# A change to a kernel

A Trainium2 kernel in raw Bass. Each change is traced through the code before it is run; then its result is given, and at the end why.

## The inputs

From the reference program:

~~~python
kernel_name = 'mk_xattn_ffn_d2_seqx_r8_b9f777'
~~~

The reference program's inputs, by name, type and shape:

~~~text
x: float32 [4, 256, 128]
ctx_1024: float32 [4, 256, 128]
L0_xattn_w_cq: float32 [128]
L0_xattn_b_cq: float32 []
L0_xattn_w_c: float32 [128]
L0_xattn_b_c: float32 []
L0_xattn_w_q: float32 [128]
L0_xattn_b_q: float32 []
L0_xattn_W_l: float32 [128, 512]
L0_xattn_b_l: float32 [128]
L0_ffn_Wg: float32 [128, 8]
L0_ffn_W1: float32 [8, 128, 256]
L0_ffn_W2: float32 [8, 128, 256]
L0_ffn_W3: float32 [8, 256, 128]
L1_xattn_W_q: float32 [128, 128]
L1_xattn_W_k: float32 [128, 128]
L1_xattn_W_v: float32 [128, 128]
L1_xattn_W_o: float32 [128, 128]
L1_xattn_b_o: float32 [128]
L1_ffn_kernel: bfloat16 [128, 128]
L1_ffn_input_scale: float32 [1]
L1_ffn_kernel_scale: float32 [1]
L1_ffn_bias: bfloat16 [128]
~~~

## The kernel

This version passes the check below. Parts that the changes do not touch are left out, as marked.

~~~python
import concourse.bass as bass
from concourse import mybir
from contextlib import ExitStack
P = 128
BATCH, SEQ = 4, 256
TOK = BATCH * SEQ
NT = TOK // P
TPB = SEQ // P
HALF = TOK // 2
TPH = NT // 2
E, HID = 8, 256
HB = HID // P
HALVES = ((0, TPH), (TPH, NT))
CHUNKS = ((0, TPH), (TPH, NT - TPB), (NT - TPB, NT))
UNITS = 2 * E
HEADS, HD = 16, 8
HPG = 4
G = HEADS // HPG
QUAD = 32
SHIFT_ROW = 24
EPS = 1e-5
ATT_SCALE = HD ** -0.5
C_AQ, C_AK, C_ONE, C_IOTA, C_ID = 0, 1, 2, 3, 3 + E
C_ZERO = C_IOTA
N_CONST = C_ID + P
S_WCQ, S_WQ, S_WC, S_B, S_SIN, S_SK, N_SMALL = 0, 1, 2, 3, 6, 7, 8
def build(nc, x_d, ctx_d, ctxT_d, small_d, const_d, wl_d, bl_d, wg_d, w12_d, w3_d,
# ... lines 28 to 31 left out
    ALU = mybir.AluOpType
    ACT = mybir.ActivationFunctionType
    AX = mybir.AxisListType
    stack = ExitStack()
    with stack:
        def sb(name, shape, dt=fp32):
            return stack.enter_context(nc.sbuf_tensor(name, shape, dt))
        def sem(name):
            return stack.enter_context(nc.semaphore(name))
        def plain(ap):
            return ap.bitcast(fp32)
        const = sb("const", [P, N_CONST])
        small = sb("small", [P, N_SMALL])
        ident = const[:, C_ID:C_ID + P]
# ... lines 46 to 54 left out
        WX = 2 * HID + HB * P
# ... lines 56 to 114 left out
        N_PROBS = HPG * TPB * SEQ
# ... lines 116 to 120 left out
        os_ = rest[:, 4 * SEQ:(4 + G) * SEQ].rearrange("p (g q) -> p g q", g=G)
        negm = sb("negm", [P, 2, TPB, P])
        den = sb("den", [P, TPB, G, HPG])
        ao = sb("ao", [P, TPB, P])
# ... lines 125 to 137 left out
        lone = {i: stack.enter_context(nc.psum_tensor(f"bank{i}", [P, 512], fp32)) for i in (0, 1, 2, 7)}
        pair = [stack.enter_context(nc.psum_tensor(f"banks{i}{i + 1}", [P, 1024], fp32)) for i in (3, 5)]
        bk = [lone[i] if i in lone else pair[(i - 3) // 2][:, 512 * ((i - 3) % 2):512 * ((i - 3) % 2 + 1)]
              for i in range(8)]
# ... lines 142 to 151 left out
        S = {n: sem(n) for n in names}
        block = stack.enter_context(nc.Block())
        @block.sync
        def _(sp):
# ... lines 156 to 161 left out
            def stage(e, parity, what, used):
                if used:
                    sp.wait_ge(S[used[0]], used[1])
                c0, c1 = (0, 2 * HID) if what == "w12" else (2 * HID, WX)
                src = wx[:, e:e + 1, :, c0:c1] if isinstance(e, int) else wx[:, bass.ds(e, 1), :, c0:c1]
                sp.dma_start(plain(wxs[:, parity:parity + 1, :, c0:c1]), plain(src))\
                    .then_inc(S[f"{what}_in{parity}"], 16)
            def spread(e, parity, reused):
                if reused:
                    sp.wait_ge(S["y_w"], 2 * (e - 1))
                src = rw_d[e:e + 1, :] if isinstance(e, int) else rw_d[bass.ds(e, 1), :]
                sp.dma_start(rwb[:, parity, :], src.broadcast_to([P, TOK])).then_inc(S[f"rwb{parity}"], 16)
            sp.wait_ge(S["w12_lo"], E)
            for parity in range(2):
# ... lines 176 to 195 left out
        def _(pool):
# ... lines 197 to 199 left out
            pool.wait_ge(S["v_zero"], 1)
            pool.memset(vones[:, :, :, HD:HD + 1], 1.0).then_inc(S["setup"], 1)
            def inverse_deviation(n, part, span):
                tiles = slice(*span)
                pool.wait_ge(S[f"ag{n}"], span[1])
                pool.tensor_scalar(vpe[:, tiles], mv[:, tiles, 1], EPS, None, ALU.add).then_inc(S[f"ve{n}"], 1)
                pool.wait_ge(S[f"ve{n}"], part + 1)
                pool.tensor_tensor(rstd[:, tiles], vpe[:, tiles], expo[:, tiles], ALU.pow).then_inc(S[f"rs{n}"], 1)
                pool.wait_ge(S[f"rs{n}"], part + 1)
# ... lines 209 to 227 left out
            def hidden_lo(n, p, first):
                for k in range(HB):
                    pool.wait_ge(S["hid_hi"], HB * n + k + 1)
                    if not first:
                        pool.wait_ge(S["y_ps"], n - 1)
                    pool.tensor_tensor(hids[:, p, 1, k, :], hid[:, k, :], plain(hids[:, p, 0, k, :]),
                                       ALU.subtract).then_inc(S["hid_lo"], 1)
            def accumulate(n, p, first):
                pool.wait_ge(S["y_w"], n + 1)
                cols = slice(p * HALF, (p + 1) * HALF)
                if first:
                    pool.tensor_copy(accT[:, cols], yw[:, p, :]).then_inc(S["y_acc"], 1)
                else:
                    pool.wait_ge(S["y_acc"], n - 1)
                    pool.tensor_tensor(accT[:, cols], accT[:, cols], yw[:, p, :], ALU.add)\
                        .then_inc(S["y_acc"], 1)
# ... lines 244 to 257 left out
            for h in range(2):
                inverse_deviation(3, h, HALVES[h])
            def values(b, first):
                if not first:
                    pool.wait_ge(S["pv_ps"], G * b)
                pool.wait_ge(S["v_ev"], 2)
                src = vall[:, TPB * b:TPB * (b + 1), :] if isinstance(b, int) else vall[:, bass.ds(TPB * b, TPB), :]
                pool.tensor_copy(vones[:, :, :, 0:HD], src.rearrange("p t (h d) -> p t h d", h=HEADS))\
                    .then_inc(S["v_s"], 1)
                pool.wait_ge(S["v_s"], b + 1)
            def masked_keys(m, g, first):
                pool.wait_ge(S["ks_s"], m + 1)
                if not first:
                    pool.wait_ge(S["s2_ps"], 2 * (m - 3))
                for j in range(2, HPG):
                    rows = slice(QUAD * j, QUAD * (j + 1))
                    pool.tensor_tensor(km[rows, g, j, :], ks[rows, g % 2, :],
                                       const[rows, C_ZERO:C_ZERO + 1].broadcast_to([QUAD, SEQ]), ALU.add).then_inc(S["km_pool"], 1)
                    pool.wait_ge(S["km_pool"], 2 * m + j - 1)
            def pool_batch(b, first, last):
                for g in range(G):
                    if not (last and g >= 2):
                        masked_keys(G * b + g + 2, (g + 2) % G, first and g < 2)
                    if g == 0 and not first:
                        values(b, False)
            for m in range(2):
                masked_keys(m, m, True)
            values(0, True)
            pool_batch(0, True, False)
            with pool.Fori(1, BATCH - 1) as b:
                pool_batch(b, False, False)
            pool_batch(BATCH - 1, False, True)
            for c, span in enumerate(CHUNKS):
                inverse_deviation(4, c, span)
        @block.scalar
        def _(act):
            act.dma_start(const[:, :], const_d).then_inc(S["ld_par"], 16)
# ... lines 295 to 300 left out
            act.wait_ge(S["ld_par"], 80)
            act.copy(ident16[:, :], ident).then_inc(S["ident16_s"], 1)
            for h in range(2):
                cols = slice(h * HALF, (h + 1) * HALF)
# ... lines 305 to 308 left out
            def w12_hi(*experts):
                act.wait_ge(S["ld_w"], 32)
                for e in experts:
                    act.copy(w12[:, e, 0, :], w12raw[:, e, :]).then_inc(S["w12_hi"], 1)
            def row_exp(b):
                act.wait_ge(S["row_max"], b // 2 + 1)
                c0 = (b % 2) * SEQ
                act.activation(brow[:, b * SEQ:(b + 1) * SEQ], bk[b // 2][0:1, c0:c0 + SEQ], ACT.Exp,
                               bias=bnmax[:, b:b + 1], accum_out=bden[:, b:b + 1]).then_inc(S["row_exp"], 1)
            def turned(b):
                act.wait_ge(S["aT_ps"], b + 1)
                act.copy(attT[:, b, :, :], bk[2 + b][:, :]).then_inc(S["aT_ev"], 1)
# ... lines 321 to 352 left out
            def hidden(n, p, first, second):
                for k in range(HB):
                    act.wait_ge(S["uv_ps"], HB * n + k + 1)
                    if not first:
                        act.wait_ge(S["gate_s"], HB * (n - 1) + k + 1)
                    act.activation(tanhs[:, k, :], bk[2 * k][:, :], ACT.Tanh, scale=0.5).then_inc(S["tanh_s"], 1)
                for k in range(HB):
                    act.wait_ge(S["hid_s"], HB * n + k + 1)
                    if not (first or second):
                        act.wait_ge(S["y_ps"], n - 1)
                    act.copy(hids[:, p, 0, k, :], hid[:, k, :]).then_inc(S["hid_hi"], 1)
# ... lines 364 to 378 left out
            for h in range(2):
                act.wait_ge(S["x3T_ps"], h + 1)
                act.copy(xT[:, 0, h * HALF:(h + 1) * HALF], bk[h][:, :]).then_inc(S["x3T_hi"], 1)
            def proj_hi(m, first):
                act.wait_ge(S["proj_ps"], m + 1)
                if not first:
                    act.wait_ge(S["ks_s"], m)
                act.copy(hiQ.bitcast(r32), bk[0][:, 0:SEQ]).then_inc(S["q_hi"], 1)
                act.activation(hiK.bitcast(r32), bk[0][:, SEQ:2 * SEQ], ACT.Identity,
                               bias=const[:, C_ONE:C_ONE + 1]).then_inc(S["k_hi"], 1)
            def masked_keys(m, g, first):
                act.wait_ge(S["ks_s"], m + 1)
                if not first:
                    act.wait_ge(S["s2_ps"], 2 * (m - 3))
                for j in range(2):
                    rows = slice(QUAD * j, QUAD * (j + 1))
                    ins = act.copy(km[rows, g, j, :], ks[rows, g % 2, :])
                ins.then_inc(S["km_act"], 1)
            def exps(m, g, r, first):
                act.wait_ge(S["s2_ps"], 2 * m + r + 1)
                if not first:
                    act.wait_ge(S["pv_ps"], m - 1)
                act.activation(probs[:, g % 2, 2 * r:2 * r + 2, :, :].rearrange("p h k q -> p (h k q)"), pair[r][:, :],
                               ACT.Exp, scale=ATT_SCALE).then_inc(S["p_s"], 1)
            def o_copy(m, g):
                act.wait_ge(S["pv_ps"], m + 1)
                act.copy(os_[:, g, :], bk[7][:, SEQ:2 * SEQ]).then_inc(S["o_ev"], 1)
            def act_batch(b, first, last):
                for g in range(G):
                    m = G * b + g
                    ahead = not (last and g >= 2)
                    if ahead:
                        masked_keys(m + 2, (g + 2) % G, first and g < 2)
                    exps(m, g, 0, first and g < 2)
                    if g == 2 and not first:
                        act.wait_ge(S["aoT_ps"], b)
                        act.copy(aoT[:, :], bk[7][:, 0:SEQ]).then_inc(S["aoT_ev"], 1)
                    late = g == 1 and not first
                    if not (last and g >= 1) and not late:
                        proj_hi(m + 3, False)
                    exps(m, g, 1, first and g < 2)
                    if not (first and g == 0):
                        o_copy(m - 1, (g - 1) % G)
                    if not (last and g >= 1) and late:
                        proj_hi(m + 3, False)
            act.wait_ge(S["km_zero"], 1)
            proj_hi(0, True)
            masked_keys(0, 0, True)
            proj_hi(1, False)
            masked_keys(1, 1, True)
            proj_hi(2, False)
            act_batch(0, True, False)
            with act.Fori(1, BATCH - 1) as b:
                act_batch(b, False, False)
            act_batch(BATCH - 1, False, True)
            def chunk_v(c):
                cols = slice(CHUNKS[c][0] * P, CHUNKS[c][1] * P)
                act.wait_ge(S["ln4"], CHUNKS[c][1])
                act.activation(fv[:, cols], f16[:, cols], ACT.Copy, scale=rs[:, 0:1]).then_inc(S["fv_s"], 1)
            def chunk_overflow(c):
                cols = slice(CHUNKS[c][0] * P, CHUNKS[c][1] * P)
                act.wait_ge(S["q_s"], c + 2)
                act.activation(fovf[:, cols], fq[:, cols], ACT.Copy, scale=144.0).then_inc(S["ovf_s"], 1)
            def chunk_turned(c):
                cols = slice(CHUNKS[c][0] * P, CHUNKS[c][1] * P)
                n = (CHUNKS[c][1] - CHUNKS[c][0]) * P // 2
                act.wait_ge(S["fT_ps"], c + 1)
                act.copy(xqT[:, cols], bk[1 + c % 2][:, 0:n].bitcast(bf16)).then_inc(S["fT_ev"], 1)
            def chunk_scaled(c):
                cols = slice(CHUNKS[c][0] * P, CHUNKS[c][1] * P)
                act.wait_ge(S["f_ps"], c + 1)
                act.activation(yb[:, cols], bk[3 + c][:, 0:(CHUNKS[c][1] - CHUNKS[c][0]) * P], ACT.Copy,
                               scale=rs[:, 2:3]).then_inc(S["y_s"], 1)
            o_copy(G * BATCH - 1, G - 1)
            act.wait_ge(S["rs_s"], 2)
            act.activation(kv, fk[:, :], ACT.Copy, scale=rs[:, 1:2]).then_inc(S["fv_s"], 1)
            act.wait_ge(S["q_s"], 1)
            act.activation(kovf[:, :], kr, ACT.Copy, scale=144.0).then_inc(S["ovf_s"], 1)
            chunk_v(0)
            chunk_v(1)
            chunk_overflow(0)
            chunk_overflow(1)
            act.wait_ge(S["aoT_ps"], BATCH)
            act.copy(aoT[:, :], bk[7][:, 0:SEQ]).then_inc(S["aoT_ev"], 1)
            chunk_turned(0)
            chunk_turned(1)
# ... lines 465 to 471 left out
        def _(dve):
            def moments(n, span, ready):
                if n > 1 and span[0] == 0:
                    dve.wait_ge(S[f"ln{n - 1}"], NT)
                for t in range(*span):
                    ready(t)
                    dve.bn_stats(stats[:, t, :], xs[:, t, :]).then_inc(S[f"st{n}"], 1)
                for t in range(*span):
                    dve.wait_ge(S[f"st{n}"], t + 1)
                    dve.bn_aggr(mv[:, t, :], stats[:, t, :]).then_inc(S[f"ag{n}"], 1)
            def scaled(n, part, span, out=xn):
                dve.wait_ge(S[f"ag{n}"], span[1])
                dve.wait_ge(S[f"rs{n}"], part + 1)
                for t in range(*span):
                    dve.tensor_scalar(out[:, t, :], xs[:, t, :], mv[:, t, 0:1], rstd[:, t:t + 1],
                                      ALU.subtract, ALU.mult).then_inc(S[f"ln{n}"], 1)
            def norm(n, ready):
                for h in range(2):
                    moments(n, HALVES[h], ready)
                for h in range(2):
                    scaled(n, h, HALVES[h])
            dve.wait_ge(S["ld_x"], 16)
            norm(1, lambda t: None)
            dve.wait_ge(S["ln1"], NT)
            dve.wait_ge(S["ld_par"], 80)
            dve.tensor_tensor(xs[:, :, :], xs[:, :, :], bl[:, :].unsqueeze(1).broadcast_to([P, NT, P]),
                              ALU.add).then_inc(S["bl_added"], 1)
            dve.tensor_tensor(bsum[:, 0:1], small[:, S_B:S_B + 1], small[:, S_B + 1:S_B + 2], ALU.add)\
# ... lines 500 to 503 left out
            def normed(b):
                for t in range(TPB * b, TPB * (b + 1)):
                    dve.wait_ge(S["s_exp"], t + 1)
                    dve.reciprocal(rinv[:, t:t + 1], rsum[:, t:t + 1]).then_inc(S["s_rinv"], 1)
                    dve.wait_ge(S["s_rinv"], t + 1)
                    dve.tensor_scalar(att[:, t, :], att[:, t, :], rinv[:, t:t + 1], None, ALU.mult)\
                        .then_inc(S["s_norm"], 1)
            for b in range(BATCH):
# ... lines 512 to 526 left out
            dve.wait_ge(S["row_exp"], BATCH)
            dve.reciprocal(bden[:, BATCH:2 * BATCH], bden[:, 0:BATCH]).then_inc(S["row_inv"], 1)
            dve.wait_ge(S["wg_hi"], 1)
            dve.tensor_tensor(wgs[:, 1, :], wg[:, :], plain(wgs[:, 0, :]), ALU.subtract).then_inc(S["wg_lo"], 1)
            dve.wait_ge(S["q2c_ev"], 1)
            for b in range(BATCH):
                dve.scalar_tensor_tensor(w14[:, b, :], wl[:, 3, :], q2c[:, b:b + 1], wl[:, 0, :], ALU.mult, ALU.add)\
                    .then_inc(S["w14_s"], 1)
            for h in range(2):
                cols = slice(h * HALF, (h + 1) * HALF)
                dve.wait_ge(S["c2q_ev"], h + 1)
                dve.tensor_tensor(ccT[:, cols], c2qT[:, cols], cT[:, cols], ALU.mult).then_inc(S["cc_ev"], 1)
            dve.wait_ge(S["bl_added"], 1)
            for h in range(2):
# ... lines 541 to 552 left out
            def routing():
# ... lines 554 to 566 left out
                dve.wait_ge(S["gap_exp"], 1)
                dve.tensor_scalar(gap[:, 2, :], gap[:, 1, :], 1.0, 2.0, ALU.add, ALU.mult).then_inc(S["route_s"], 1)
                dve.wait_ge(S["route_s"], 2)
                dve.reciprocal(gap[:, 2, :], gap[:, 2, :]).then_inc(S["route_s"], 1)
                dve.wait_ge(S["route_s"], 3)
                dve.tensor_tensor(gap[:, 3, :], gap[:, 1, :], gap[:, 2, :], ALU.mult).then_inc(S["route_s"], 1)
                iota = const[:, C_IOTA:C_IOTA + E].unsqueeze(1).broadcast_to([P, NT, E])
                for r in range(2):
                    dve.wait_ge(S["route_s"], 4)
                    dve.tensor_tensor(route[:, r, :, :], iota, topf[:, :, r:r + 1].broadcast_to([P, NT, E]),
                                      ALU.is_equal).then_inc(S["route_s"], 1)
                for r in range(2):
                    dve.wait_ge(S["route_s"], 5 + r)
                    dve.tensor_tensor(route[:, r, :, :], route[:, r, :, :],
                                      gap[:, 2 + r, :].unsqueeze(2).broadcast_to([P, NT, E]), ALU.mult)\
                        .then_inc(S["route_s"], 1)
                dve.wait_ge(S["route_s"], 8)
                dve.tensor_tensor(rw[:, :, :], route[:, 0, :, :], route[:, 1, :, :], ALU.add).then_inc(S["route_s"], 1)
            def hidden(n, first):
                for k in range(HB):
                    dve.wait_ge(S["tanh_s"], HB * n + k + 1)
                    if not first:
                        dve.wait_ge(S["hid_s"], HB * (n - 1) + k + 1)
                    dve.scalar_tensor_tensor(gated[:, k, :], tanhs[:, k, :], 1.0, bk[2 * k][:, :],
                                             ALU.add, ALU.mult).then_inc(S["gate_s"], 1)
                    dve.wait_ge(S["gate_s"], HB * n + k + 1)
                    if not first:
                        dve.wait_ge(S["hid_lo"], HB * (n - 1) + k + 1)
                    dve.tensor_tensor(hid[:, k, :], gated[:, k, :], bk[2 * k + 1][:, :], ALU.mult)\
                        .then_inc(S["hid_s"], 1)
            def weigh(n, parity, pair, h, first):
                dve.wait_ge(S["y_ps"], n + 1)
                cols = slice(h * HALF, (h + 1) * HALF)
                dve.wait_ge(S[f"rwb{parity}"], 16 * pair + 16)
                if not first:
                    dve.wait_ge(S["y_acc"], n - 1)
                dve.tensor_tensor(yw[:, h, :], bk[4 + h][:, :], rwb[:, parity, cols], ALU.mult)\
                    .then_inc(S["y_w"], 1)
            routing()
# ... lines 606 to 630 left out
            dve.wait_ge(S["ld_att"], 7 * 16)
            dve.tensor_tensor(xs[:, :, :], xs[:, :, :], bo[:, :].unsqueeze(1).broadcast_to([P, NT, P]),
                              ALU.add).then_inc(S["bo_added"], 1)
            def stack_queries(m, g, first):
                dve.wait_ge(S["q_hi"], m + 1)
                dve.wait_ge(S["k_hi"], m + 1)
                if not first:
                    dve.wait_ge(S["s1_ps"], 4 * (m - 3))
                    dve.wait_ge(S["qa_s"], m - 3)
                dve.scalar_tensor_tensor(qs[:, g, :], hiQ, const[:, C_AQ:C_AQ + 1],
                                         bk[0][:, 0:SEQ], ALU.mult, ALU.add).then_inc(S["qs_s"], 1)
            def stack_keys(m, g, first):
                dve.wait_ge(S["k_hi"], m + 1)
                if not first or g >= 2:
                    dve.wait_ge(S["km_act"], m - 1)
                    dve.wait_ge(S["km_pool"], 2 * (m - 1))
                dve.scalar_tensor_tensor(ks[:, g % 2, :], hiK, const[:, C_AK:C_AK + 1],
                                         bk[0][:, SEQ:2 * SEQ], ALU.mult, ALU.add).then_inc(S["ks_s"], 1)
            def maxima(m, g, pieces, first):
                for r in pieces:
                    dve.wait_ge(S["s1_ps"], 4 * m + r + 1)
                    if not first:
                        dve.wait_ge(S["mT_ps"], m - 1)
                    c0 = SHIFT_ROW + 2 * QUAD * (r % 2)
                    dve.tensor_reduce(negm[:, g % 2, r // 2, c0:c0 + QUAD + 1:QUAD],
                                      bk[1 + r % 2][:, :].rearrange("p (h k) -> p h k", h=2),
                                      AX.X, ALU.max, negate=True).then_inc(S["s1_max"], 1)
            def shifted(m, g, first):
                dve.wait_ge(S["mT_ps"], m + 1)
                dve.wait_ge(S["qs_s"], m + 1)
                if not first:
                    dve.wait_ge(S["s2_ps"], 2 * (m - 3))
                dve.tensor_tensor(qa[:, g, :], bk[2][:, 0:SEQ], plain(qs[:, g, :]), ALU.add).then_inc(S["qa_s"], 1)
            def normalise(b):
                for t in range(TPB):
                    bank = bk[7] if t == 0 else bk[0]
                    heads = bank[:, :].rearrange("p (g h r) -> p g h r", g=G, h=HPG)
                    dve.wait_ge(S["oT_ps"], 2 * b + t + 1)
                    dve.reciprocal(den[:, t, :, :].unsqueeze(3), heads[:, :, :, HD:HD + 1]).then_inc(S["den_s"], 1)
                    dve.wait_ge(S["den_s"], 2 * b + t + 1)
                    dve.tensor_tensor(ao[:, t, :].rearrange("p (g h d) -> p g h d", g=G, h=HPG),
                                      heads[:, :, :, 0:HD], den[:, t, :, :].unsqueeze(3).broadcast_to([P, G, HPG, HD]),
                                      ALU.mult).then_inc(S["ao_s"], 1)
            def add_attention(b, tiles):
                dve.wait_ge(S["wo_ps"], b + 1)
                dve.tensor_tensor(xs[:, tiles, :], xs[:, tiles, :],
                                  bk[7][:, 0:SEQ].rearrange("p (t d) -> p t d", t=TPB), ALU.add)\
                    .then_inc(S["x3_s"], 1)
            def dve_batch(b, first, last):
                for g in range(G):
                    m = G * b + g
                    more = not (last and g == G - 1)
                    ahead = not (last and g >= 2)
                    if more:
                        maxima(m + 1, (g + 1) % G, (0,), first and g == 0)
                    if ahead:
                        stack_queries(m + 2, (g + 2) % G, first and g < 2)
                    shifted(m, g, first)
                    if ahead:
                        stack_keys(m + 2, (g + 2) % G, first and g < 2)
                    if more:
                        maxima(m + 1, (g + 1) % G, (1,), first and g == 0)
                    if g == 1 and not first:
                        normalise(b - 1)
                    if g == 3 and not first:
                        tiles = bass.ds(TPB * (b - 1), TPB) if not last else slice(TPB * (b - 1), TPB * b)
                        add_attention(b - 1, tiles)
                    if more:
                        maxima(m + 1, (g + 1) % G, (2, 3), first and g == 0)
            dve.wait_ge(S["bo_added"], 1)
            dve.wait_ge(S["setup"], 1)
            dve.wait_ge(S["km_zero"], 1)
            for m in range(2):
                stack_queries(m, m, True)
                stack_keys(m, m, True)
            maxima(0, 0, range(4), True)
            dve_batch(0, True, False)
            with dve.Fori(1, BATCH - 1) as b:
                dve_batch(b, False, False)
            dve_batch(BATCH - 1, False, True)
            dve.reciprocal(rs[:, 0:2], small[:, S_SIN:S_SIN + 2]).then_inc(S["rs_s"], 1)
            dve.tensor_tensor(rs[:, 2:3], small[:, S_SIN:S_SIN + 1], small[:, S_SK:S_SK + 1], ALU.mult)\
                .then_inc(S["rs_s"], 1)
            def to_e4m3(dst, v, e, q, ovf, scaled_s, step, base, q_s, ovf_s, h):
                dve.wait_ge(S[scaled_s], h + 1)
                dve.tensor_scalar(e.bitcast(i32), v.bitcast(i32), 0x7F800000, None, ALU.bitwise_and)\
                    .then_inc(S[step], 1)
                dve.wait_ge(S[step], base + 1)
                dve.tensor_scalar(e, e, 2.0 ** -6, 1.5 * 2.0 ** 20, ALU.max, ALU.mult).then_inc(S[step], 1)
                dve.wait_ge(S[step], base + 2)
                dve.tensor_tensor(q, v, e, ALU.add).then_inc(S[step], 1)
# ... lines 722 to 724 left out
                dve.wait_ge(S[ovf_s], h + 1)
                dve.scalar_tensor_tensor(dst, ovf, 0.0, q, ALU.mult, ALU.add).then_inc(S["xq_s"], 1)
            def chunk_rounded(c):
                cols = slice(CHUNKS[c][0] * P, CHUNKS[c][1] * P)
                to_e4m3(xq[:, cols], fv[:, cols], fe[:, cols], fq[:, cols], fovf[:, cols],
                        "fv_s", "f_s", 3 * (c + 1), "q_s", "ovf_s", c + 1)
            def chunk_out(c):
                cols = slice(CHUNKS[c][0] * P, CHUNKS[c][1] * P)
                tiles = slice(*CHUNKS[c])
                n = CHUNKS[c][1] - CHUNKS[c][0]
                dve.wait_ge(S["y_s"], c + 1)
                dve.tensor_tensor(yz[:, cols].rearrange("p (t d) -> p t d", t=n),
                                  yb[:, cols].rearrange("p (t d) -> p t d", t=n),
                                  fb[:, :].unsqueeze(1).broadcast_to([P, n, P]), ALU.add).then_inc(S["yz_s"], 1)
                dve.wait_ge(S["yz_s"], c + 1)
                dve.tensor_tensor(res[:, tiles, :], xs[:, tiles, :], yz[:, cols].rearrange("p (t d) -> p t d", t=n),
                                  ALU.add).then_inc(S["out_s"], 1)
            f16_tiles = f16.rearrange("p (t d) -> p t d", t=NT)
            for c in range(2):
                moments(4, CHUNKS[c], lambda t: dve.wait_ge(S["x3_s"], t // TPB + 1))
            to_e4m3(kq[:, :], kv, ke, kr, kovf[:, :], "fv_s", "f_s", 0, "q_s", "ovf_s", 0)
            for c in range(2):
                scaled(4, c, CHUNKS[c], f16_tiles)
            for c in range(2):
                chunk_rounded(c)
            normalise(BATCH - 1)
            add_attention(BATCH - 1, slice(NT - TPB, NT))
            moments(4, CHUNKS[2], lambda t: dve.wait_ge(S["x3_s"], BATCH))
            chunk_out(0)
            scaled(4, 2, CHUNKS[2], f16_tiles)
            chunk_out(1)
            chunk_rounded(2)
            chunk_out(2)
        @block.tensor
        def _(pe):
            def three(out, w, x, start, stop):
                pe.matmul(out, w[0], x[0], start=start, stop=False)
                pe.matmul(out, w[0], x[1], start=False, stop=False)
                return pe.matmul(out, w[1], x[0], start=False, stop=stop)
            def turn(ln, out, banks):
                for h in range(2):
                    for t in range(TPH):
                        pe.wait_ge(S[ln], h * TPH + t + 1)
                        ins = pe.transpose(bk[banks[h]][:, t * P:(t + 1) * P], xn[:, h * TPH + t, :], ident)
                    ins.then_inc(S[out], 1)
            pe.wait_ge(S["ld_par"], 80)
            turn("ln1", "cT_ps", (0, 1))
            pe.wait_ge(S["ld_ctx"], 32)
            def scores_of(b):
                pe.wait_ge(S["cpT_ev"], b // 2 + 1)
                for t in range(TPB):
                    tile = b * TPB + t
                    ins = pe.matmul(bk[2 + b][:, t * SEQ:(t + 1) * SEQ], cpT[:, tile * P:(tile + 1) * P],
                                    ctxT[:, b * SEQ:(b + 1) * SEQ], start=True, stop=True)
                ins.then_inc(S["s_ps"], 1)
            def attention_turned(b):
                pe.wait_ge(S["s_norm"], b * TPB + TPB)
                for t in range(TPB):
                    tile = b * TPB + t
                    for q in range(TPB):
                        ins = pe.transpose(bk[2 + b][:, q * SEQ + t * P:q * SEQ + (t + 1) * P],
                                           att[:, tile, q * P:(q + 1) * P], ident)
                ins.then_inc(S["aT_ps"], 1)
            for b in range(BATCH):
# ... lines 789 to 797 left out
            for h in range(2):
                for t in range(TPH):
                    ins = pe.matmul(bk[h][0:1, t * P:(t + 1) * P], cv[:, h * TPH + t:h * TPH + t + 1], ident,
                                    start=True, stop=True)
                ins.then_inc(S["row_ps"], 1)
# ... lines 803 to 810 left out
            def context_to_query(b):
                pe.wait_ge(S["aT_ev"], b + 1)
                for q in range(TPB):
                    ins = pe.matmul(bk[b // 2][:, (b % 2) * SEQ:(b % 2 + 1) * SEQ], ctx[:, b * TPB + q, :],
                                    attT[:, b, q, :], start=q == 0, stop=q == TPB - 1)
                if b % 2:
                    ins.then_inc(S["c2q_ps"], 1)
# ... lines 818 to 841 left out
            def logits():
                pe.wait_ge(S["wg_lo"], 1)
                for tile in range(NT):
                    cols = slice(tile * P, (tile + 1) * P)
                    ins = three(bk[7][:, tile * E:(tile + 1) * E], (xT[:, 0, cols], xT[:, 1, cols]),
                                (wgs[:, 0, :], wgs[:, 1, :]), True, True)
                ins.then_inc(S["logit_ps"], 1)
# ... lines 849 to 861 left out
            def down(n, pair, parity, h, first):
                pe.wait_ge(S[f"w3_in{parity}"], 16 * pair + 16)
                pe.wait_ge(S["hid_lo"], HB * (n + 1))
                if not first:
                    pe.wait_ge(S["y_w"], n - 1)
                for k in range(HB):
                    c0 = 2 * HID + k * P
                    ins = three(bk[4 + h][:, :], (wxs[:, parity, 0, c0:c0 + P], wxs[:, parity, 1, c0:c0 + P]),
                                (hids[:, h, 0, k, :], hids[:, h, 1, k, :]), k == 0, k == HB - 1)
                ins.then_inc(S["y_ps"], 1)
# ... lines 872 to 883 left out
            for h in range(2):
                for t in range(TPH):
                    ins = pe.transpose(bk[4 + h][0:E, t * P:(t + 1) * P], rw[:, h * TPH + t, :], ident)
                ins.then_inc(S["rwT_ps"], 1)
            up(1, 0, 0, 1, False)
# ... lines 889 to 898 left out
            for h in range(2):
                pe.wait_ge(S["y_acc"], UNITS - 1 + h)
                for t in range(TPH):
                    ins = pe.transpose(bk[6 + h][:, t * P:(t + 1) * P], accT[:, h * HALF + t * P:h * HALF + (t + 1) * P],
                                       ident)
                ins.then_inc(S["accT_ps"], 1)
            turn("ln3", "x3T_ps", (0, 1))
            def project(m, g, b, first, late):
                if not first:
                    pe.wait_ge(S["ks_s"], m)
                if late is not None:
                    pe.wait_ge(S["ao_s"], late)
                cols = slice(b * SEQ, (b + 1) * SEQ) if isinstance(b, int) else bass.ds(SEQ * b, SEQ)
                for a, src in enumerate((xT, ctxTs)):
                    ins = three(bk[0][:, a * SEQ:(a + 1) * SEQ],
                                (wqk[:, 0, a, g * P:(g + 1) * P], wqk[:, 1, a, g * P:(g + 1) * P]),
                                (src[:, 0, cols], src[:, 1, cols]), True, True)
                ins.then_inc(S["proj_ps"], 1)
            def scores(m, g, r, first):
                pe.wait_ge(S["qs_s"], m + 1)
                if r % 2 == 0:
                    pe.wait_ge(S["km_act"], m + 1)
                else:
                    pe.wait_ge(S["km_pool"], 2 * (m + 1))
                if r == 1 and not first:
                    pe.wait_ge(S["qa_s"], m)
                elif r > 1 or not first:
                    pe.wait_ge(S["s1_max"], 4 * m + r - 1)
                t, pair = r // 2, r % 2
                pe.matmul(bk[1 + r % 2][:, :], qs[:, g, t * P:(t + 1) * P],
                          km[:, g, 2 * pair:2 * pair + 2, :].rearrange("p h k -> p (h k)"),
                          start=True, stop=True).then_inc(S["s1_ps"], 1)
            def turn_maxima(m, g):
                pe.wait_ge(S["s1_max"], 4 * (m + 1))
                for t in range(TPB):
                    ins = pe.transpose(bk[2][:, t * P:(t + 1) * P], negm[:, g % 2, t, :], ident)
                ins.then_inc(S["mT_ps"], 1)
            def shifted_scores(m, g, r, first):
                pe.wait_ge(S["qa_s"], m + 1)
                if not first:
                    pe.wait_ge(S["p_s"], 2 * (m - 1) + r + 1)
                for a in range(2):
                    j = 2 * r + a
                    for t in range(TPB):
                        ins = pe.matmul(bk[3 + j][:, t * SEQ:(t + 1) * SEQ], km[:, g, j, t * P:(t + 1) * P],
                                        qa[:, g, :], start=True, stop=True)
                ins.then_inc(S["s2_ps"], 1)
            def outputs(m, g, b, r, first):
                pe.wait_ge(S["p_s"], 2 * m + r + 1)
                pe.wait_ge(S["v_s"], b + 1)
                if not first:
                    pe.wait_ge(S["o_ev"], m)
                for j in range(2 * r, 2 * r + 2):
                    for t in range(TPB):
                        ins = pe.matmul(bk[7][QUAD * j:QUAD * (j + 1), SEQ:2 * SEQ], vones[:, t, g * HPG + j, :],
                                        probs[:, g % 2, j, t, :], start=t == 0, stop=t == TPB - 1,
                                        tile_position=(0, QUAD * j))
                if r == 1:
                    ins.then_inc(S["pv_ps"], 1)
            def turn_outputs(b):
                pe.wait_ge(S["o_ev"], G * (b + 1))
                for t in range(TPB):
                    bank = bk[7] if t == 0 else bk[0]
                    for g in range(G):
                        ins = pe.transpose(bank[:, g * P:(g + 1) * P], os_[:, g, t * P:(t + 1) * P], ident)
                    ins.then_inc(S["oT_ps"], 1)
            def turn_normalised(b):
                pe.wait_ge(S["ao_s"], 2 * (b + 1))
                for t in range(TPB):
                    ins = pe.transpose(bk[7][:, t * P:(t + 1) * P], ao[:, t, :], ident)
                ins.then_inc(S["aoT_ps"], 1)
            def output_layer(b):
                pe.wait_ge(S["aoT_ev"], b + 1)
                for t in range(TPB):
                    ins = pe.matmul(bk[7][:, t * P:(t + 1) * P], aoT[:, t * P:(t + 1) * P], wo[:, :],
                                    start=True, stop=True)
                ins.then_inc(S["wo_ps"], 1)
            def pe_batch(b, first, last):
                for g in range(G):
                    m = G * b + g
                    more = not (last and g == G - 1)
                    late = not first and g > 0
                    turn_maxima(m, g)
                    if not late and not (first and g == 0):
                        outputs(m - 1, (g - 1) % G, b if g else b - 1, 0, first and g == 1)
                    if more:
                        scores(m + 1, (g + 1) % G, 1, False)
                    shifted_scores(m, g, 0, first and g == 0)
                    if late:
                        pe.wait_ge(S["o_ev"], m - 1)
                    if late and g == 1:
                        pe.wait_ge(S["ks_s"], m + 3)
                        turn_outputs(b - 1)
                    if late and g == 2:
                        turn_normalised(b - 1)
                    if late and g == 3:
                        output_layer(b - 1)
                    if more:
                        scores(m + 1, (g + 1) % G, 2, False)
                    shifted_scores(m, g, 1, first and g == 0)
                    if more:
                        scores(m + 1, (g + 1) % G, 3, False)
                    turning = late and g == 1
                    if not (last and g >= 1) and not turning:
                        project(m + 3, (g + 3) % G, b + (g + 3) // G, False, None)
                    if late and g == 1:
                        pe.wait_ge(S["ao_s"], TPB * b)
                    if late and g == 2:
                        pe.wait_ge(S["aoT_ev"], b)
                    if late and g == 3:
                        pe.wait_ge(S["x3_s"], b)
                    if late:
                        outputs(m - 1, g - 1, b, 0, False)
                    if not (first and g == 0):
                        outputs(m - 1, (g - 1) % G, b if g else b - 1, 1, first and g == 1)
                    if not (last and g >= 1) and turning:
                        project(m + 3, (g + 3) % G, b + (g + 3) // G, False, TPB * b)
                    if not (last and g >= 2):
                        scores(m + 2, (g + 2) % G, 0, False)
            pe.wait_ge(S["x3T_lo"], 2)
            pe.wait_ge(S["ctx_lo"], 1)
            pe.wait_ge(S["wqk_lo"], 1)
            project(0, 0, 0, True, None)
            project(1, 1, 0, False, None)
            for r in range(2):
                scores(0, 0, r, True)
            project(2, 2, 0, False, None)
            for r in range(2, 4):
                scores(0, 0, r, True)
            scores(1, 1, 0, False)
            pe_batch(0, True, False)
            with pe.Fori(1, BATCH - 1) as b:
                pe_batch(b, False, False)
            pe_batch(BATCH - 1, False, True)
            for r in range(2):
                outputs(G * BATCH - 1, G - 1, BATCH - 1, r, False)
            turn_outputs(BATCH - 1)
            turn_normalised(BATCH - 1)
            output_layer(BATCH - 1)
            pe.wait_ge(S["ident16_s"], 1)
            def chunk_turn(c):
                pe.wait_ge(S["xq_s"], c + 2)
                if c >= 2:
                    pe.wait_ge(S["fT_ev"], c - 1)
                for t in range(*CHUNKS[c]):
                    c0 = (t - CHUNKS[c][0]) * P // 2
                    ins = pe.transpose(bk[1 + c % 2][:, c0:c0 + P // 2].bitcast(bf16), xq[:, t * P:(t + 1) * P],
                                       ident16[:, :])
                ins.then_inc(S["fT_ps"], 1)
            def chunk_product(c):
                pe.wait_ge(S["fT_ev"], c + 1)
                for t in range(*CHUNKS[c]):
                    c0 = (t - CHUNKS[c][0]) * P
                    ins = pe.matmul(bk[3 + c][:, c0:c0 + P], xqT[:, t * P:(t + 1) * P], kq[:, :],
                                    start=True, stop=True)
                ins.then_inc(S["f_ps"], 1)
# ... lines 1055 to 1060 left out
def kernel(**inputs):
# ... lines 1062 to 1066 left out
    def rows(v):
        return np.ascontiguousarray(np.broadcast_to(v.reshape(1, -1), (P, v.size)))
    def tiles(v):
        return np.ascontiguousarray(v.reshape(NT, P, P).transpose(1, 0, 2))
    def stacked(w):
        out = np.zeros((P, G, HPG, 4, HD), w.dtype)
        out[:, :, :, 0:3, :] = w.reshape(P, G, HPG, 1, HD)
        return out.reshape(P, G * P)
    const = np.zeros((P, N_CONST), np.float32)
    row = np.arange(P) % QUAD
    const[:, C_AQ] = -1.0 * (row // HD == 1)
    const[:, C_AK] = -1.0 * (row // HD == 2) + 1.0 * (row == SHIFT_ROW)
    const[:, C_ONE] = row == SHIFT_ROW
    const[:, C_IOTA:C_IOTA + E] = np.arange(E)
# ... lines 1081 to 1096 left out
    args = [nc.dram_tensor(f"in_{k}", v.shape, mybir.dt.from_np(v.dtype), kind="ExternalInput").ap()
            for k, v in arrays.items()]
    out = nc.dram_tensor("out", (P, NT, P), mybir.dt.float32, kind="ExternalOutput").ap()
    routing = nc.dram_tensor("routing", (E, TOK), mybir.dt.float32, kind="Internal").ap()
# ... lines 1101 to 1104 left out
~~~

## The check

Each version is built for the chip and then run in the instruction-level simulator with its race detector on. The run must end, and the outputs must be finite and agree with the reference within bounds. A version can fail by a data race, a semaphore race, a deadlock, NaN or inf, wrong values, a read of memory that it has not written, or a refusal by the build. The simulator fills memory that was never written with NaN and refuses most reads of bytes that still belong to an earlier tile.

## Change 1, to the kernel above

~~~diff
--- before.py
+++ after.py
@@ -276,10 +276,10 @@
                     pool.wait_ge(S["km_pool"], 2 * m + j - 1)
             def pool_batch(b, first, last):
                 for g in range(G):
+                    if g == 1 and not first:
+                        values(b, False)
                     if not (last and g >= 2):
                         masked_keys(G * b + g + 2, (g + 2) % G, first and g < 2)
-                    if g == 0 and not first:
-                        values(b, False)
             for m in range(2):
                 masked_keys(m, m, True)
             values(0, True)
@@ -407,20 +407,17 @@
                 for g in range(G):
                     m = G * b + g
                     ahead = not (last and g >= 2)
+                    if not first or g >= 2:
+                        o_copy(m - 2, (g - 2) % G)
                     if ahead:
                         masked_keys(m + 2, (g + 2) % G, first and g < 2)
                     exps(m, g, 0, first and g < 2)
                     if g == 2 and not first:
                         act.wait_ge(S["aoT_ps"], b)
                         act.copy(aoT[:, :], bk[7][:, 0:SEQ]).then_inc(S["aoT_ev"], 1)
-                    late = g == 1 and not first
-                    if not (last and g >= 1) and not late:
+                    if not (last and g >= 1):
                         proj_hi(m + 3, False)
                     exps(m, g, 1, first and g < 2)
-                    if not (first and g == 0):
-                        o_copy(m - 1, (g - 1) % G)
-                    if not (last and g >= 1) and late:
-                        proj_hi(m + 3, False)
             act.wait_ge(S["km_zero"], 1)
             proj_hi(0, True)
             masked_keys(0, 0, True)
@@ -449,7 +446,8 @@
                 act.wait_ge(S["f_ps"], c + 1)
                 act.activation(yb[:, cols], bk[3 + c][:, 0:(CHUNKS[c][1] - CHUNKS[c][0]) * P], ACT.Copy,
                                scale=rs[:, 2:3]).then_inc(S["y_s"], 1)
-            o_copy(G * BATCH - 1, G - 1)
+            for g in range(G - 2, G):
+                o_copy(G * (BATCH - 1) + g, g)
             act.wait_ge(S["rs_s"], 2)
             act.activation(kv, fk[:, :], ACT.Copy, scale=rs[:, 1:2]).then_inc(S["fv_s"], 1)
             act.wait_ge(S["q_s"], 1)
@@ -661,16 +659,15 @@
                 if not first:
                     dve.wait_ge(S["s2_ps"], 2 * (m - 3))
                 dve.tensor_tensor(qa[:, g, :], bk[2][:, 0:SEQ], plain(qs[:, g, :]), ALU.add).then_inc(S["qa_s"], 1)
-            def normalise(b):
-                for t in range(TPB):
-                    bank = bk[7] if t == 0 else bk[0]
-                    heads = bank[:, :].rearrange("p (g h r) -> p g h r", g=G, h=HPG)
-                    dve.wait_ge(S["oT_ps"], 2 * b + t + 1)
-                    dve.reciprocal(den[:, t, :, :].unsqueeze(3), heads[:, :, :, HD:HD + 1]).then_inc(S["den_s"], 1)
-                    dve.wait_ge(S["den_s"], 2 * b + t + 1)
-                    dve.tensor_tensor(ao[:, t, :].rearrange("p (g h d) -> p g h d", g=G, h=HPG),
-                                      heads[:, :, :, 0:HD], den[:, t, :, :].unsqueeze(3).broadcast_to([P, G, HPG, HD]),
-                                      ALU.mult).then_inc(S["ao_s"], 1)
+            def normalise(b, t):
+                bank = bk[7 * t]
+                heads = bank[:, :].rearrange("p (g h r) -> p g h r", g=G, h=HPG)
+                dve.wait_ge(S["oT_ps"], 2 * b + t + 1)
+                dve.reciprocal(den[:, t, :, :].unsqueeze(3), heads[:, :, :, HD:HD + 1]).then_inc(S["den_s"], 1)
+                dve.wait_ge(S["den_s"], 2 * b + t + 1)
+                dve.tensor_tensor(ao[:, t, :].rearrange("p (g h d) -> p g h d", g=G, h=HPG),
+                                  heads[:, :, :, 0:HD], den[:, t, :, :].unsqueeze(3).broadcast_to([P, G, HPG, HD]),
+                                  ALU.mult).then_inc(S["ao_s"], 1)
             def add_attention(b, tiles):
                 dve.wait_ge(S["wo_ps"], b + 1)
                 dve.tensor_tensor(xs[:, tiles, :], xs[:, tiles, :],
@@ -690,13 +687,17 @@
                         stack_keys(m + 2, (g + 2) % G, first and g < 2)
                     if more:
                         maxima(m + 1, (g + 1) % G, (1,), first and g == 0)
+                    if more:
+                        maxima(m + 1, (g + 1) % G, (2,), first and g == 0)
                     if g == 1 and not first:
-                        normalise(b - 1)
+                        normalise(b - 1, 0)
+                    if more:
+                        maxima(m + 1, (g + 1) % G, (3,), first and g == 0)
+                    if g == 1 and not first:
+                        normalise(b - 1, 1)
                     if g == 3 and not first:
                         tiles = bass.ds(TPB * (b - 1), TPB) if not last else slice(TPB * (b - 1), TPB * b)
                         add_attention(b - 1, tiles)
-                    if more:
-                        maxima(m + 1, (g + 1) % G, (2, 3), first and g == 0)
             dve.wait_ge(S["bo_added"], 1)
             dve.wait_ge(S["setup"], 1)
             dve.wait_ge(S["km_zero"], 1)
@@ -747,7 +748,8 @@
                 scaled(4, c, CHUNKS[c], f16_tiles)
             for c in range(2):
                 chunk_rounded(c)
-            normalise(BATCH - 1)
+            for t in range(TPB):
+                normalise(BATCH - 1, t)
             add_attention(BATCH - 1, slice(NT - TPB, NT))
             moments(4, CHUNKS[2], lambda t: dve.wait_ge(S["x3_s"], BATCH))
             chunk_out(0)
@@ -943,25 +945,21 @@
                         ins = pe.matmul(bk[3 + j][:, t * SEQ:(t + 1) * SEQ], km[:, g, j, t * P:(t + 1) * P],
                                         qa[:, g, :], start=True, stop=True)
                 ins.then_inc(S["s2_ps"], 1)
-            def outputs(m, g, b, r, first):
-                pe.wait_ge(S["p_s"], 2 * m + r + 1)
+            def outputs(m, g, b, first):
+                pe.wait_ge(S["p_s"], 2 * (m + 1))
                 pe.wait_ge(S["v_s"], b + 1)
                 if not first:
                     pe.wait_ge(S["o_ev"], m)
-                for j in range(2 * r, 2 * r + 2):
+                for j in range(HPG):
                     for t in range(TPB):
                         ins = pe.matmul(bk[7][QUAD * j:QUAD * (j + 1), SEQ:2 * SEQ], vones[:, t, g * HPG + j, :],
                                         probs[:, g % 2, j, t, :], start=t == 0, stop=t == TPB - 1,
                                         tile_position=(0, QUAD * j))
-                if r == 1:
-                    ins.then_inc(S["pv_ps"], 1)
-            def turn_outputs(b):
-                pe.wait_ge(S["o_ev"], G * (b + 1))
-                for t in range(TPB):
-                    bank = bk[7] if t == 0 else bk[0]
-                    for g in range(G):
-                        ins = pe.transpose(bank[:, g * P:(g + 1) * P], os_[:, g, t * P:(t + 1) * P], ident)
-                    ins.then_inc(S["oT_ps"], 1)
+                ins.then_inc(S["pv_ps"], 1)
+            def turn_outputs(b, t):
+                for g in range(G):
+                    ins = pe.transpose(bk[7 * t][:, g * P:(g + 1) * P], os_[:, g, t * P:(t + 1) * P], ident)
+                ins.then_inc(S["oT_ps"], 1)
             def turn_normalised(b):
                 pe.wait_ge(S["ao_s"], 2 * (b + 1))
                 for t in range(TPB):
@@ -977,44 +975,38 @@
                 for g in range(G):
                     m = G * b + g
                     more = not (last and g == G - 1)
-                    late = not first and g > 0
                     turn_maxima(m, g)
-                    if not late and not (first and g == 0):
-                        outputs(m - 1, (g - 1) % G, b if g else b - 1, 0, first and g == 1)
+                    if not first or g >= 2:
+                        outputs(m - 2, (g - 2) % G, b if g >= 2 else b - 1, first and g == 2)
                     if more:
                         scores(m + 1, (g + 1) % G, 1, False)
+                        scores(m + 1, (g + 1) % G, 2, False)
+                    if g == 1 and not first:
+                        pe.wait_ge(S["o_ev"], G * b)
+                        pe.wait_ge(S["ks_s"], m + 3)
+                        turn_outputs(b - 1, 0)
                     shifted_scores(m, g, 0, first and g == 0)
-                    if late:
-                        pe.wait_ge(S["o_ev"], m - 1)
-                    if late and g == 1:
-                        pe.wait_ge(S["ks_s"], m + 3)
-                        turn_outputs(b - 1)
-                    if late and g == 2:
-                        turn_normalised(b - 1)
-                    if late and g == 3:
-                        output_layer(b - 1)
-                    if more:
-                        scores(m + 1, (g + 1) % G, 2, False)
                     shifted_scores(m, g, 1, first and g == 0)
                     if more:
                         scores(m + 1, (g + 1) % G, 3, False)
-                    turning = late and g == 1
-                    if not (last and g >= 1) and not turning:
-                        project(m + 3, (g + 3) % G, b + (g + 3) // G, False, None)
-                    if late and g == 1:
-                        pe.wait_ge(S["ao_s"], TPB * b)
-                    if late and g == 2:
-                        pe.wait_ge(S["aoT_ev"], b)
-                    if late and g == 3:
-                        pe.wait_ge(S["x3_s"], b)
-                    if late:
-                        outputs(m - 1, g - 1, b, 0, False)
-                    if not (first and g == 0):
-                        outputs(m - 1, (g - 1) % G, b if g else b - 1, 1, first and g == 1)
-                    if not (last and g >= 1) and turning:
-                        project(m + 3, (g + 3) % G, b + (g + 3) // G, False, TPB * b)
+                    if not first:
+                        pe.wait_ge(S["o_ev"], m - 1)
+                    if g == 1 and not first:
+                        turn_outputs(b - 1, 1)
+                    if g == 2 and not first:
+                        turn_normalised(b - 1)
+                    if g == 3 and not first:
+                        output_layer(b - 1)
+                    if not (last and g >= 1):
+                        project(m + 3, (g + 3) % G, b + (g + 3) // G, False, TPB * b - 1 if g == 1 and not first else None)
                     if not (last and g >= 2):
                         scores(m + 2, (g + 2) % G, 0, False)
+                    if g == 1 and not first:
+                        pe.wait_ge(S["ao_s"], TPB * b)
+                    if g == 2 and not first:
+                        pe.wait_ge(S["aoT_ev"], b)
+                    if g == 3 and not first:
+                        pe.wait_ge(S["x3_s"], b)
             pe.wait_ge(S["x3T_lo"], 2)
             pe.wait_ge(S["ctx_lo"], 1)
             pe.wait_ge(S["wqk_lo"], 1)
@@ -1030,9 +1022,11 @@
             with pe.Fori(1, BATCH - 1) as b:
                 pe_batch(b, False, False)
             pe_batch(BATCH - 1, False, True)
-            for r in range(2):
-                outputs(G * BATCH - 1, G - 1, BATCH - 1, r, False)
-            turn_outputs(BATCH - 1)
+            for g in range(G - 2, G):
+                outputs(G * (BATCH - 1) + g, g, BATCH - 1, False)
+            pe.wait_ge(S["o_ev"], G * BATCH)
+            for t in range(TPB):
+                turn_outputs(BATCH - 1, t)
             turn_normalised(BATCH - 1)
             output_layer(BATCH - 1)
             pe.wait_ge(S["ident16_s"], 1)
~~~

### Trace

1. The diff, in order.
- Pool: `values(b, False)` moves from after `masked_keys` at g=0 to before `masked_keys` at g=1 (vones, pv_ps, v_s, km_pool).
- Activation: `o_copy(m - 1)` at the end becomes `o_copy(m - 2)` at the start; `proj_hi(m + 3)` always sits between the two `exps` (os_, bk[7], bk[0], o_ev). The tail gets two o_copies.
- Vector: `normalise(b, t)` is split by t, with t=0 on bk[0] and t=1 on bk[7]; maxima 2 comes before the first half, maxima 3 between the halves (den, ao, ao_s).
- Tensor: `outputs` does all four heads, two units behind; `turn_outputs(b, t)` is split; scores 2 moves before `shifted_scores`; `project` at g=1 waits ao_s `TPB * b - 1`; the bank 7 waits move to the end of the iteration. The tail is adapted.

2. Pool. Can `values(b)` overwrite vones still in use? It waits `pv_ps` at G*b. For b=1 that is 4, meaning outputs(0..3). outputs(3) is issued at m=5 with batch index 0 (`b if g >= 2 else b - 1`), needing v_s 1. outputs(4), at m=6, needs v_s 2, which this copy gives. Does the wait block Pool in a cycle? masked_keys(6) is already done at g=0, and PE at m=5 reaches outputs(3) after turn_maxima(5), whose scores need km_pool only up to unit 5. masked_keys(7), issued after values(1), is first needed by scores(7, ...), later than outputs(3). No cycle. In the last batch, values(3) waits 12, met at m=13.

3. The probs slots. `exps(m)` waits `pv_ps` at m-1, so outputs(m-2) must have finished before slot g%2 is rewritten. With m=2 it needs pv_ps 1, given by outputs(0) at PE m=2. PE issues it after turn_maxima(2) and before shifted_scores(2). With m=5, pv_ps 4 comes from outputs(3) at m=5. The new p_s wait `2 * (m + 1)` covers both halves of the unit consumed.

4. os_ and o_ev. outputs(m) waits o_ev m, so o_copy(m-1) has emptied bk[7] cols 256:512. At b=1: o_copy(2) at Activation m=4, o_copy(3) at m=5, which makes o_ev 4, the value `pe.wait_ge(S["o_ev"], G * b)` asks for before both turns. That copy is first in iteration 5, so no later exps delays it. Is os_[0] overwritten while turned? o_copy(4) needs pv_ps 5, from outputs(4) at PE m=6, after both turn_outputs(0, t) on the PE queue; the Trainium skill states that MATMULs start and complete in program order, and a transpose is a MATMUL. The wait removed from `turn_outputs` is thus replaced.

5. Bank 0 at g=1, m=5. `turn_outputs(0, 0)` writes all 512 columns of bk[0], holding projection 7. The wait `ks_s` at m+3=8 means stack_keys(7) is done; that waited k_hi 8, follows stack_queries(7) on Vector, and k_hi follows q_hi on Activation. All readers are finished. Next writer: project(8), with late = 2*1-1 = 1. ao_s reaches 1 at the multiply of normalise(0, 0), after its reciprocal. For b=2, late=3 and the count after t=0 is 2*1+1=3. In the last batch project is absent at g>=1; the next bk[0] writer is the tail turn, after ao_s 6 was awaited at m=13.

6. Does m=5 deadlock? PE: turn_maxima(5), outputs(3), scores(6,1) waiting qa_s 6, scores(6,2) waiting s1_max 25. Vector: maxima(6,0) makes 25, stack_queries(7), shifted(5) makes qa_s 6, stack_keys(7) makes ks_s 8, then maxima 1 and 2. stack_keys(7) needs km_pool 12, units 0 to 5, done before values(1). PE then turns t=0, shifted_scores(5), scores(6,3) needing s1_max 26. Vector after maxima 2 takes normalise(0,0), needing oT_ps 1, already issued. maxima(6,3) needs scores(6,3), issued before the second turn and not after it. PE turns t=1, projects 8 at ao_s 1, issues scores(7,0) at s1_max 27 (maxima(6,2) gives it), then waits ao_s 2, which normalise(0,1) delivers. Activation sits at proj_hi(8) before exps(5,1); shifted_scores(5,1) needs only exps(4,1), and project(8) needs no p_s of unit 5. The chain closes.

7. Bank 7. At m=5 `turn_outputs(0, 1)` writes the whole bank after o_ev 4; readers end at ao_s 2, awaited before outputs(4) at m=6. At m=6, `wait_ge(S["o_ev"], m - 1)` is 5, so o_copy(4) no longer reads when turn_normalised(0) writes; aoT_ev 1 is awaited at the end. At m=7, o_ev 6, then output_layer(0), then x3_s 1 at the end. Vector reaches add_attention after maxima(8,3), and scores(8,3) precedes output_layer. At m=8 outputs(6) starts only after x3_s 1. No other engine touches the bank at the same time as PE.

8. Banks 1 and 2. scores(m+1,2) now precedes shifted_scores; bk[1] was read by maxima(m+1,0), covered by s1_max 4(m+1)+1. scores 3 on bk[2] waits for maxima 1. The s1_ps order stays r = 1, 2, 3, then next 0, so the counts name the same events.

9. Does a new Activation order starve aoT? At m=6 its copy waits aoT_ps 1 after exps(6,0); turn_normalised(0) precedes project(9), which proj_hi(9) awaits afterwards. Consistent.

10. Tail. After m=15, outputs(13) is done; outputs(14) and (15) need o_ev 14 and 15 and p_s 30 and 32. Activation's o_copy(13) is at m=15, then 14 and 15, so o_ev reaches 16. turn_outputs(3, t) follows, and the split normalise loops over t. Later scratch writes: Vector's f16 comes after `to_e4m3` waits fv_s, given by Activation after o_copy(15), hence after pv_ps 16, as before. The layouts of rest, f16 and fv are left out; the order relative to probs readers is unchanged.

11. Operands keep their engines and memories: Vector reads one PSUM tensor in the normalise multiply, and `bk[7 * t]` gives banks 0 and 7 only. First batch: outputs(0) skips the o_ev wait through `first and g == 2`; outputs(1) waits o_ev 1 from o_copy(0).

12. Weighing: no fault was found. The riskiest new access is turning into bk[0] while projections still pass through it; `pe.wait_ge(S["ks_s"], m + 3)` closes the earlier side and the ao_s wait `TPB * b - 1` the later. The forecast is a pass.

Verdict before the run: it passes the check (chance of passing: 90 in 100).

### Result

The version passed the check.

## Why change 1 passed

A near version failed with a data race:

~~~text
PsumBankConflict: PSUM bank conflict (core 0): PE WRITE(bank0) and the earlier DVE READ(bank0) both use PSUM bank 0, partitions 0-31, and nothing orders them: the earlier instruction is DVE instruction #335 and engine PE is only synchronized with DVE instructions through #334.
[cut]
~~~

From that version to this one:

~~~diff
--- before.py
+++ after.py
@@ -661,13 +661,12 @@
                 dve.tensor_tensor(qa[:, g, :], bk[2][:, 0:SEQ], plain(qs[:, g, :]), ALU.add).then_inc(S["qa_s"], 1)
             def normalise(b, t):
-                if True:
-                    bank = bk[7 * t]
-                    heads = bank[:, :].rearrange("p (g h r) -> p g h r", g=G, h=HPG)
-                    dve.wait_ge(S["oT_ps"], 2 * b + t + 1)
-                    dve.reciprocal(den[:, t, :, :].unsqueeze(3), heads[:, :, :, HD:HD + 1]).then_inc(S["den_s"], 1)
-                    dve.wait_ge(S["den_s"], 2 * b + t + 1)
-                    dve.tensor_tensor(ao[:, t, :].rearrange("p (g h d) -> p g h d", g=G, h=HPG),
-                                      heads[:, :, :, 0:HD], den[:, t, :, :].unsqueeze(3).broadcast_to([P, G, HPG, HD]),
-                                      ALU.mult).then_inc(S["ao_s"], 1)
+                bank = bk[7 * t]
+                heads = bank[:, :].rearrange("p (g h r) -> p g h r", g=G, h=HPG)
+                dve.wait_ge(S["oT_ps"], 2 * b + t + 1)
+                dve.reciprocal(den[:, t, :, :].unsqueeze(3), heads[:, :, :, HD:HD + 1]).then_inc(S["den_s"], 1)
+                dve.wait_ge(S["den_s"], 2 * b + t + 1)
+                dve.tensor_tensor(ao[:, t, :].rearrange("p (g h d) -> p g h d", g=G, h=HPG),
+                                  heads[:, :, :, 0:HD], den[:, t, :, :].unsqueeze(3).broadcast_to([P, G, HPG, HD]),
+                                  ALU.mult).then_inc(S["ao_s"], 1)
             def add_attention(b, tiles):
                 dve.wait_ge(S["wo_ps"], b + 1)
@@ -985,6 +984,5 @@
                     if g == 1 and not first:
                         pe.wait_ge(S["o_ev"], G * b)
-                        if not last:
-                            pe.wait_ge(S["ks_s"], m + 3)
+                        pe.wait_ge(S["ks_s"], m + 3)
                         turn_outputs(b - 1, 0)
                     shifted_scores(m, g, 0, first and g == 0)
~~~

The tightest place is `turn_outputs(b - 1, 0)`, which now writes all of bk[0] before `shifted_scores`, while Vector still reads projections there. In the last batch m is 13. Vector issues `maxima(14, ...)` piece 0, `stack_queries(15)`, `shifted(13)`, then `stack_keys(15)`, which reads bk[0] and raises ks_s to 16.

PE's other waits before the turn stop short of that read. `scores(14, ..., 1)` needs qa_s 14, given by `shifted(13)`, and `scores(14, ..., 2)` needs s1_max 57, given earlier still. Only `pe.wait_ge(S["ks_s"], m + 3)`, which asks for 16, covers `stack_keys(15)`. It can be met, since units 0 to 15 make 16 increments.

The near version put that line under `if not last:`. Its message has PE writing bank 0 against DVE read #335, with PE synchronized only through #334. These are likely `stack_keys(15)` and `shifted(13)`; the message does not name them. Activation's reads are covered, because `stack_queries(15)` waits for k_hi 16 before `shifted(13)`.

The rule is in the message and also in the Trainium skill's PSUM page: two engines on one bank and quadrant must be ordered. The other differing lines only drop `if True:`.

On a chip. No chip run of this version is shown, and a pass in the simulator leaves that open.

The trace in hindsight. The forecast was right. Step 5 decided it: it named the ks_s wait as what frees bk[0] from projection 7 before the turn, and step 12 picked that access as the riskiest. 

Step 5 ran that wait only at m=5 (value 8). For the last batch it followed only the next writer of bk[0], and did not work out the 16 at m=13 where the near version broke. Step 6's chain for m=5 recounts correctly: qa_s 6, s1_max 25 to 27, ks_s 8, ao_s 1 then 2.

Step 10's remark on the scratch layouts rested on left-out lines. The result settles that doubt, and the deadlock questions of steps 2 and 6, for the simulator only.

To carry over. When a transpose borrows a PSUM bank that another engine still reads, find the last read in queue order and check that the writer's wait covers that very read in every batch, the last included.
